# A change to a kernel

A Trainium2 kernel in Tile. Each change is traced through the code before it is run; then its result is given, and at the end why.

## The inputs

From the reference program:

~~~python
kernel_name = 'mk_cond_seq_d2_seqx_r2_ed7e4c'
~~~

The reference program's inputs, by name, type and shape:

~~~text
x: float32 [128, 128, 1024]
itok_B_1_2: int32 [128]
L0_cond_W_down: float32 [3, 1024, 512]
L0_cond_b_down: float32 [3, 512]
L0_cond_W_up: float32 [3, 512, 1024]
L0_cond_b_up: float32 [3, 1024]
L0_cond_gamma: float32 [3, 1024]
L0_cond_beta: float32 [3, 1024]
L1_cond_W_down: float32 [3, 1024, 512]
L1_cond_b_down: float32 [3, 512]
L1_cond_W_up: float32 [3, 512, 1024]
L1_cond_b_up: float32 [3, 1024]
L1_cond_ln_w: float32 [3, 1024]
L1_cond_ln_b: float32 [3, 1024]
~~~

## The kernel

This version passes the check below. Lines that stand in the diff are not repeated here, as marked.

~~~python
import heapq
import itertools
from contextlib import ExitStack
import concourse.bass as bass
import concourse.tile as tile
from concourse import mybir
from concourse.bass import ds, ts
from concourse._compat import with_exitstack
F32 = mybir.dt.float32
I32 = mybir.dt.int32
AF = mybir.ActivationFunctionType
ALU = mybir.AluOpType
ENG = mybir.EngineType
AX = mybir.AxisListType
IN_ORDER = mybir.DependencyInfo(mybir.DependencyClass.NoSync, mybir.DependencyReason.DATA)
P = 128
SQ = 32
NQ = P // SQ
LN_EPS = 1e-05
@with_exitstack
def kernel_body(
    ctx: ExitStack,
    tc: tile.TileContext,
    x: bass.AP,
    itok: bass.AP,
    layers: list,
    out: bass.AP,
):
    nc = tc.nc
    B, S, H = x.shape
    R, _, K = layers[0][0].shape
# ... lines 32 to 38 stand in the diff
    work = ctx.enter_context(tc.tile_pool(name="work", bufs=2))
    small = ctx.enter_context(tc.tile_pool(name="small", bufs=3))
    psum = ctx.enter_context(tc.tile_pool(name="psum", bufs=2, space=bass.MemoryType.PSUM))
    dram = ctx.enter_context(tc.tile_pool(name="mid", bufs=1, space=bass.MemoryType.DRAM))
    NI = NPAIR + 1
    hd = [dram.tile([2, S, K], F32, tag=f"hd{n}", name=f"hd{n}") for n in range(NI)]
    mid = [dram.tile([2, S, H], F32, tag=f"mid{n}", name=f"mid{n}") for n in range(NI)]
# ... lines 46 to 74 stand in the diff
        return t
    def bias_table(v, tag):
        n = v.shape[1] // 2
        t = table(v, tag)
# ... lines 79 to 218 stand in the diff
            engines=engines,
            min_val=0,
# ... lines 221 to 231 stand in the diff
        for s, src in enumerate(srcs):
            n = src.shape[-1] // NQ
            for q in range(NQ):
                nc.sync.dma_start(
                    t[s][ts(q, SQ)], src[:, ts(q, n)].rearrange("(a t) c -> t a c", t=SQ)
                )
    def x_of(layer, n, engine):
        if layer:
            return [mid[n][s] for s in range(2)]
        return [x[ds(i, 1)].rearrange("o s h -> (o s) h") for i in samples(n, engine)]
    def winograd_sums(dst, a):
        half = a.shape[2] // 2
        a11, a12, a21, a22 = (a[:, i, ts(k, half)] for i in range(2) for k in range(2))
        nc.gpsimd.tensor_tensor(dst[:, 1], a11, a21, ALU.subtract)
        nc.gpsimd.tensor_tensor(a21, a21, a22, ALU.add)
        nc.gpsimd.tensor_tensor(dst[:, 0], a21, a11, ALU.subtract)
        nc.gpsimd.tensor_tensor(dst[:, 2], a12, dst[:, 0], ALU.subtract)
    def product(ps, a, w, r, cols, start=False):
        n = a.shape[1]
        for j in range(n):
# ... lines 252 to 258 stand in the diff
            )
    BANKS = {"b": 3, "a": 2, "e": 3}
    def bank(t, tag):
        return psum.tile([P, 512], F32, tag=t, name=f"{t}{tag}", bufs=BANKS[t])
    def seeded(t, tag, bias, r, cols):
        ps = bank(t, tag)
        k = "be".index(t)
# ... lines 266 to 324 stand in the diff
            self.xq = [
                flat("q", 4, f"xq{self.tag}_{s}", H).rearrange("p (a c) -> p a c", a=NQ)
                for s in range(2)
            ]
            quartered(self.xq, x_of(self.layer, self.n, ENG.SP))
        def load_rest(self):
            pass
        def prepare(self):
            self.a = flat("t", 3, "xT" + self.tag).rearrange("p (s j c) -> p s j c", s=2, c=P)
            for s in range(2):
                nc.vector.transpose(
                    self.a[:, s].rearrange("p j (a t) -> p j a t", t=SQ),
                    self.xq[s].rearrange("p a (j i) -> p j a i", i=SQ),
                )
            self.sums = None
            if self.n < NPAIR:
                self.sums = flat("s", 3, "S" + self.tag, 1792)[:, 0:1536].rearrange(
# ... lines 342 to 350 stand in the diff
            return self.h[:, s, ts(k, K // 2)]
        def begin(self, s, k, ps):
            nc.scalar.copy(self.part(s, k), ps[:, 0 : K // 2])
        def end(self, s, k, ps):
            y = self.part(s, k)
            nc.vector.tensor_tensor(y, ps[:, 0 : K // 2], y, ALU.add)
            nc.scalar.activation(y, y, AF.Gelu)
        def whole(self, s, k, ps):
            nc.scalar.activation(self.part(s, k), ps[:, 0 : K // 2], AF.Gelu)
        def finish(self):
            at = 12.5
            return [(at, lambda: nc.scalar.dma_start(hd[self.n].rearrange("s p n -> p s n"), self.h))]
# ... lines 363 to 369 stand in the diff
            self.hq = flat("q", 4, "hq" + self.tag, H).rearrange(
                "p (s a c) -> p s a c", s=2, a=NQ
            )
            quartered([self.hq[:, s] for s in range(2)], [hd[self.n][s] for s in range(2)])
        def load_rest(self):
            self.x = flat("t", 3, "x" + self.tag).rearrange("p (s n) -> p s n", s=2)
            for s, src in enumerate(x_of(self.layer, self.n, ENG.SP)):
                nc.sync.dma_start(self.x[:, s], src)
        def prepare(self):
            both = flat("s", 3, "hT" + self.tag, 1792)
            self.a = both[:, 0:1024].rearrange("p (s j c) -> p s j c", s=2, c=P)
            for s in range(2):
                nc.vector.transpose(
                    self.a[:, s].rearrange("p j (a t) -> p j a t", t=SQ),
                    self.hq[:, s].rearrange("p a (j i) -> p j a i", i=SQ),
                )
            self.sums = None
# ... lines 387 to 393 stand in the diff
        def part(self, s, k):
            return self.x[:, s, ts(k, H // 2)]
        def begin(self, s, k, ps):
            y = self.part(s, k)
            nc.vector.tensor_tensor(y, ps, y, ALU.add)
        def end(self, s, k, ps):
            y = self.part(s, k)
            nc.vector.scalar_tensor_tensor(
                y, ps, 1.0, y, ALU.mult, ALU.add, accum_out=self.stat[:, s, k : k + 1]
            )
        whole = end
# ... lines 405 to 411 stand in the diff
                    "p o n -> p (o n)"
                )
                def squares(s=s, box=box, one=one):
                    part, box["m"], box["v"] = one("part"), one("mean"), one("var")
                    nc.scalar.mul(part, self.stat[:, s], -1.0 / H)
                    m, v = box["m"][:, 0:1], box["v"][:, 0:1]
                    nc.scalar.activation(m, part[:, 0:1], AF.Identity, bias=part[:, 1:2])
                    box["o"] = flat("q", 4, f"o{self.tag}_{s}", H)
                    nc.scalar.activation(box["o"], self.x[:, s], AF.Square, bias=m, accum_out=v)
                    nc.scalar.activation(v, v, AF.Identity, bias=eps, scale=1.0 / H)
                    nc.gpsimd.tensor_tensor(v, v, mhalf[:, 0:1], ALU.pow)
                def scaled(s=s, box=box, row=row):
                    nc.vector.scalar_tensor_tensor(
                        box["o"], self.x[:, s], box["m"][:, 0:1], row(self.ph.gamma), ALU.add, ALU.mult
                    )
                def stored(s=s, box=box, row=row):
                    o, v = box["o"], box["v"][:, 0:1]
                    if s == 0:
                        nc.scalar.mul(o, o, v)
                        nc.gpsimd.tensor_tensor(o, o, row(self.ph.beta), ALU.add)
                    else:
                        nc.vector.scalar_tensor_tensor(o, o, v, row(self.ph.beta), ALU.mult, ALU.add)
                    if self.layer == 0:
                        dst = mid[self.n][s]
                    else:
                        i = reg(perm, 2 * self.n + s, [ENG.SP], B - 1)
                        dst = out[ds(i, 1)].rearrange("o s h -> (o s) h")
                    nc.sync.dma_start(dst, o)
                steps += [(t, squares), (t + 1.3, scaled), (t + 3.1, stored)]
            return steps
    SLOTS = 7
    events = []
# ... lines 444 to 479 stand in the diff
                item = box["item"]
                item.prepare()
                for time, step in item.products() + item.finish():
                    at(base + time, step)
            at(base + (-7.2 if ph is phases[2] and m < 3 else kind.PREPARE), go)
        if k + 1 < len(phases):
            nxt = phases[k + 1]
            if nxt.up:
                at(base - 2 * SLOTS, lambda nxt=nxt: nxt.load_bias("bu"))
                at(base - 2 * SLOTS + 3, nxt.set_bias)
                at(base - 2 * SLOTS, nxt.load_gamma)
                at(base + 2 * SLOTS - 1, nxt.load_beta)
            else:
                at(base + 1.6, lambda nxt=nxt: nxt.load_bias("bu"))
# ... lines 494 to 517 stand in the diff
            issued[i.engine] = i
_INS = [
    "x", "itok_B_1_2",
    "L0_cond_W_down", "L0_cond_b_down", "L0_cond_W_up", "L0_cond_b_up", "L0_cond_gamma", "L0_cond_beta",
    "L1_cond_W_down", "L1_cond_b_down", "L1_cond_W_up", "L1_cond_b_up", "L1_cond_ln_w", "L1_cond_ln_b",
]
def kernel(**inputs):
    import numpy as _np
    import concourse.bacc as _bacc
    import concourse.tile as _tile
    from concourse import mybir as _mybir
    from concourse.bass_utils import run_bass_kernel_spmd as _run
    nc = _bacc.Bacc("TRN2", target_bir_lowering=False, num_devices=1)
    arrays, args = {}, []
    for name in _INS:
        a = _np.ascontiguousarray(inputs[name])
        arrays[f"in_{name}_dram"] = a
        args.append(nc.dram_tensor(f"in_{name}_dram", a.shape, _mybir.dt.from_np(a.dtype), kind="ExternalInput").ap())
    shape = inputs["x"].shape
    out = nc.dram_tensor("out_0_dram", shape, F32, kind="ExternalOutput").ap()
    with _tile.TileContext(nc) as tc:
        kernel_body(tc, args[0], args[1], [args[2:8], args[8:14]], out)
    r = _run(nc, [arrays], core_ids=[0])
    return r.results[0]["out_0_dram"]
~~~

## The check

Each version is built for the chip and then run in the instruction-level simulator with its race detector on. The run must end, and the outputs must be finite and agree with the reference within bounds. A version can fail by a data race, a semaphore race, a deadlock, NaN or inf, wrong values, a read of memory that it has not written, or a refusal by the build. The simulator fills memory that was never written with NaN and refuses most reads of bytes that still belong to an earlier tile. Tile gives a tile its slot at its first write; tiles of one tag take their slots in the order in which the code first writes them, while other ready work may be reordered; a deadlock over slots is found when the kernel is built. The race detector takes semaphore waits and drains, with what follows from them, as order. Queue order serves between TensorE's matmuls and transposes, except in the row-tile case below; on another engine it does not order a compute instruction's write after an earlier compute instruction's read, whatever the distance. It also counts as data races, when nothing orders them, two engines on one PSUM bank and 32-partition quadrant, reads included; two matmuls from different row tiles of one tiling mode into one bank and quadrant; and two Pool instructions in which different Q7 cores both read or both write the same 16 partitions, the cores being counted from each operand's start partition. A wait on an engine's compute instruction covers its earlier compute instructions. Most reads of SBUF or PSUM bytes last written under another tensor's name are refused, padding included.

## Change 1, to the kernel above

~~~diff
--- before.py
+++ after.py
@@ -32,7 +32,6 @@
     assert S == P and B == P and H == 2 * K and R == 3
     NPAIR = (B - R + 1) // 2
     W = H
-    FIRST = ["B11", "B21", "T3", "B22", "T1", "T2", "T4"]
     ORDER = ["B11", "B21", "T2", "T1", "T3", "B22", "T4"]
     const = ctx.enter_context(tc.tile_pool(name="const", bufs=1))
     wpool = ctx.enter_context(tc.tile_pool(name="weights", bufs=1))
@@ -46,29 +45,26 @@
     scratch = {
         (layer, up): {
             t: dram.tile([P, R, W], F32, tag=f"{t}_{layer}{up}", name=f"{t}_{layer}{up}")
-            for t in ("T1", "T2", "T3", "T4")
+            for t in ORDER
         }
         for layer in range(2)
         for up in (0, 1)
     }
     def flat(tag, bufs, name, size=2048):
         return work.tile([P, size], F32, tag=tag, name=name, bufs=bufs)
-    def block_rows(layer, up, name, q, r):
-        w = layers[layer][2 if up else 0]
-        rows, cols = w.shape[1] // NQ, w.shape[2] // 2
-        k, n = int(name[1]) - 1, int(name[2]) - 1
-        src = w[r, ds(q * rows + k * rows // 2, rows // 2), ts(n, cols)]
-        return src.rearrange("(j i) c -> i j c", i=SQ)
-    def load_block(dst, layer, up, name, roles):
-        cols = layers[layer][2 if up else 0].shape[2] // 2
-        for q in range(NQ):
-            for k, r in enumerate(roles):
-                nc.sync.dma_start(
-                    dst[ts(q, SQ), k].rearrange("p (j c) -> p j c", c=cols),
-                    block_rows(layer, up, name, q, r),
-                )
-    def weight_tile(name):
-        return wpool.tile([P, R, W], F32, tag="w", name=name, bufs=8)
+    NSLOT = 8
+    wall = wpool.tile([P, NSLOT, R * W], F32, name="wall")
+    class Block:
+        def __init__(self, slot):
+            self.slot = slot
+            self.v = wall[:, slot].rearrange("p (r n) -> p r n", n=W)
+        def rhs(self, r, j, cols):
+            return self.v[:, ds(r, 1), ts(j, cols)]
+    class Half:
+        def __init__(self, v, half):
+            self.v, self.half = v, half
+        def rhs(self, r, j, cols):
+            return self.v[:, ds(r, 1), j, self.half]
     def table(v, tag):
         t = wpool.tile([P, R, H], F32, tag=tag, name=tag)[:, :, 0 : v.shape[1]]
         nc.scalar.dma_start(t, v.rearrange("(o r) n -> o r n", o=1).to_broadcast((P, R, v.shape[1])))
@@ -79,140 +75,175 @@
         def subtract():
             nc.vector.tensor_tensor(t[:, :, n:], t[:, :, n:], t[:, :, 0:n], ALU.subtract)
         return t, subtract
-    def first_weights():
-        t = {}
-        for name in ("B11", "B21", "B12", "B22"):
-            t[name] = weight_tile(name + "_00")
-            load_block(t[name], 0, 0, name, range(R))
-        return t
-    def first_sums(t):
-        for name in ("T1", "T2", "T4"):
-            t[name] = weight_tile(name + "_00")
+    rows_of = [
+        wall[:, 2 * k : 2 * k + 2]
+        .rearrange("p k n -> p (k n)")
+        .rearrange("p (r j h c) -> p r j h c", r=R, h=2, c=K // 2)
+        for k in range(2)
+    ]
+    def load_rows(k):
+        w = layers[0][0]
         for r in range(R):
-            nc.vector.tensor_tensor(t["T1"][:, r], t["B12"][:, r], t["B11"][:, r], ALU.subtract)
-            nc.vector.tensor_tensor(t["T2"][:, r], t["B22"][:, r], t["T1"][:, r], ALU.subtract)
+            for q in range(NQ):
+                src = w[r, ds(q * H // NQ + k * P, P), :].rearrange("(j i) c -> i j c", i=SQ)
+                nc.scalar.dma_start(
+                    rows_of[k][ts(q, SQ), r].rearrange("p j h c -> p j (h c)"), src
+                )
+    first_weights = {
+        "B11": Half(rows_of[0], 0),
+        "B21": Half(rows_of[1], 0),
+        "B22": Half(rows_of[1], 1),
+        "T3": Half(rows_of[0], 1),
+        "T1": Block(4),
+        "T2": Block(5),
+        "T4": Block(6),
+    }
+    def first_sum(name):
+        b11, b12, b21, b22 = (rows_of[k][:, :, :, h] for k in range(2) for h in range(2))
+        t1, t2, t4 = (
+            first_weights[n].v.rearrange("p r (j c) -> p r j c", c=K // 2) for n in ("T1", "T2", "T4")
+        )
+        o, a, b = {
+            "T1": (t1, b12, b11),
+            "T2": (t2, b22, t1),
+            "T3": (b12, b22, b12),
+            "T4": (t4, b21, t2),
+        }[name]
         for r in range(R):
-            nc.vector.tensor_tensor(t["B12"][:, r], t["B22"][:, r], t["B12"][:, r], ALU.subtract)
-            nc.vector.tensor_tensor(t["T4"][:, r], t["B21"][:, r], t["T2"][:, r], ALU.subtract)
-        t["T3"] = t.pop("B12")
-    def load_later(layer, up, r):
-        u = wpool.tile([P, 3, W], F32, tag="bu", name="sums_u")
-        v = wpool.tile([P, 3, W], F32, tag="gamma", name="sums_v")
-        for k, name in enumerate(("B11", "B12", "B22")):
-            load_block(u[:, k : k + 1], layer, up, name, [r])
-        load_block(v[:, 0:1], layer, up, "B21", [r])
-        return u, v
-    def later_sums(layer, up, r, u, v):
-        nc.vector.tensor_tensor(v[:, 1], u[:, 1], u[:, 0], ALU.subtract)
-        nc.vector.tensor_tensor(v[:, 2], u[:, 2], v[:, 1], ALU.subtract)
-        nc.vector.tensor_tensor(u[:, 1], u[:, 2], u[:, 1], ALU.subtract)
-        nc.vector.tensor_tensor(v[:, 0], v[:, 0], v[:, 2], ALU.subtract)
-        for name, src in (("T1", v[:, 1]), ("T2", v[:, 2]), ("T3", u[:, 1]), ("T4", v[:, 0])):
-            nc.sync.dma_start(scratch[layer, up][name][:, r], src)
-    def load_weight(t, layer, up, name):
-        t[name] = weight_tile(f"{name}_{layer}{up}")
-        if name[0] == "B":
-            load_block(t[name], layer, up, name, range(R))
-        else:
-            nc.sync.dma_start(t[name], scratch[layer, up][name])
+            nc.vector.tensor_tensor(o[:, r], a[:, r], b[:, r], ALU.subtract)
+    class Sums:
+        def __init__(self, layer, up, k):
+            self.w = layers[layer][2 if up else 0]
+            self.cols = self.w.shape[2] // 2
+            self.to = {name: t[:, k] for name, t in scratch[layer, up].items()}
+            self.k = k
+        def rows(self, name, q):
+            rows = self.w.shape[1] // NQ
+            k, n = int(name[1]) - 1, int(name[2]) - 1
+            src = self.w[ds(self.r, 1), ds(q * rows + k * rows // 2, rows // 2), ts(n, self.cols)]
+            return src.rearrange("o (j i) c -> i (o j) c", i=SQ)
+        def form(self, t, q):
+            return t[ts(q, SQ)].rearrange("p (j c) -> p j c", c=self.cols)
+        def load(self):
+            self.r = reg(from_first, self.k, [ENG.SP], R - 1)
+            u = wpool.tile([P, R, H], F32, tag="bu", name="sums_u")
+            v = wpool.tile([P, R, H], F32, tag="gamma", name="sums_v")
+            self.B11, self.B12, self.B22 = (u[:, k] for k in range(3))
+            self.T1, self.T2, self.B21 = (v[:, k] for k in range(3))
+            for name in ("B11", "B12", "B22", "B21"):
+                for q in range(NQ):
+                    nc.sync.dma_start(self.form(getattr(self, name), q), self.rows(name, q))
+        def copy(self, name):
+            for q in range(NQ):
+                nc.sync.dma_start(self.form(self.to[name], q), self.rows(name, q))
+        def sum(self, name):
+            o, a, b = {
+                "T1": (self.T1, self.B12, self.B11),
+                "T2": (self.T2, self.B22, self.T1),
+                "T3": (self.B12, self.B22, self.B12),
+                "T4": (self.B21, self.B21, self.T2),
+            }[name]
+            nc.vector.tensor_tensor(o, a, b, ALU.subtract)
+        def store(self):
+            for name, t in (("T1", self.T1), ("T2", self.T2), ("T3", self.B12), ("T4", self.B21)):
+                nc.sync.dma_start(self.to[name], t)
+    class Phase:
+        def __init__(self, layer, up):
+            self.layer, self.up, self.weights = layer, up, {}
+            self.vectors = layers[layer][3:] if up else layers[layer][1:2]
+        def load_bias(self, tag):
+            self.next_bias, self.subtract = bias_table(self.vectors[0], tag)
+        def set_bias(self):
+            self.subtract()
+            self.bias = self.next_bias
+        def load_gamma(self):
+            self.gamma = table(self.vectors[1], "gamma")
+        def load_beta(self):
+            self.beta = table(self.vectors[2], "beta")
     area = flat("s", 3, "sorting", 1792)
     used = [0]
-    def f32(shape, name):
-        n = 1
-        for k in shape[1:]:
-            n *= k
+    def f32(n):
         piece = area[:, used[0] : used[0] + n]
         used[0] += n
         assert used[0] <= 1152
-        if len(shape) == 3:
-            piece = piece.rearrange("p (a b) -> p a b", b=shape[2])
         return piece
-    def clamped(raw, shape, name):
-        low = f32(shape, name)
-        nc.vector.tensor_scalar(low, raw, float(-R), float(R - 1), ALU.max, ALU.min)
-        wrap = f32(shape, name)
-        nc.vector.tensor_scalar(wrap, low, 0.0, float(R), ALU.is_lt, ALU.mult)
-        nc.vector.tensor_tensor(low, low, wrap, ALU.add)
-        return low
-    raw_row = const.tile([P, B], I32, name="raw_row")
-    nc.sync.dma_start(raw_row, itok.rearrange("(o b) -> o b", o=1).to_broadcast((P, B)))
-    raw_col = const.tile([P, 1], I32, name="raw_col")
-    nc.sync.dma_start(raw_col, itok.rearrange("(b o) -> b o", o=1))
-    weights = first_weights()
+    def counted(o, in0, scalar, op0, in1):
+        n = in0.shape[1]
+        nc.vector.scalar_tensor_tensor(
+            junk[:, 0:n], in0, scalar, in1, op0, ALU.mult, accum_out=o
+        )
+    raw = const.tile([P, B], I32, name="raw")
+    nc.sync.dma_start(raw, itok.rearrange("(o b) -> o b", o=1).to_broadcast((P, B)))
+    load_rows(0)
+    phases = [Phase(layer, up) for layer in range(2) for up in (0, 1)]
+    phases[0].load_bias("beta")
+    load_rows(1)
     iota_i = const.tile([P, B], I32, name="iota_i")
     nc.gpsimd.iota(iota_i, [[1, B]], base=0, channel_multiplier=0)
     iota_c = const.tile([P, 1], I32, name="iota_c")
     nc.gpsimd.iota(iota_c, [[0, 1]], base=0, channel_multiplier=1)
-    iota_row, iota_col = f32([P, B], "iota_row"), f32([P, 1], "iota_col")
-    nc.vector.tensor_copy(iota_row, iota_i)
-    nc.vector.tensor_copy(iota_col, iota_c)
-    mhalf = const.tile([P, 2], F32, name="mhalf")
-    nc.vector.memset(mhalf, -0.5)
-    eps = const.tile([P, 1], F32, name="eps")
-    nc.vector.memset(eps, LN_EPS)
-    role_row = clamped(raw_row, [P, B], "role_row")
-    role_col = clamped(raw_col, [P, 1], "role_col")
-    eq, lower = f32([P, B], "eq"), f32([P, B], "lower")
-    nc.vector.tensor_scalar(eq, role_row, role_col, None, ALU.is_equal)
-    nc.vector.tensor_scalar(lower, iota_row, iota_col, None, ALU.is_lt)
-    nc.vector.tensor_tensor(lower, lower, eq, ALU.mult)
-    rank = f32([P, 1], "rank")
-    nc.vector.tensor_reduce(rank, lower, AX.X, ALU.add)
-    count = f32([P, R], "count")
-    hit = f32([P, B], "hit")
-    for r in range(R):
-        nc.vector.tensor_scalar(hit, role_row, float(r), None, ALU.is_equal)
-        nc.vector.tensor_reduce(count[:, r : r + 1], hit, AX.X, ALU.add)
-    count_i = const.tile([P, R], I32, name="count_i")
-    nc.vector.tensor_copy(count_i, count)
-    odd_i = const.tile([P, R], I32, name="odd_i")
-    nc.vector.tensor_scalar(odd_i, count_i, 1, None, ALU.bitwise_and)
-    odd, even = f32([P, R], "odd"), f32([P, R], "even")
-    nc.vector.tensor_copy(odd, odd_i)
-    nc.vector.tensor_tensor(even, count, odd, ALU.subtract)
-    own = f32([P, 3], "own")
-    nc.vector.memset(own, 0.0)
-    pref = f32([P, R, 3], "pref")
-    nc.vector.memset(pref, 0.0)
-    sel = f32([P, R], "sel")
-    for r in range(R):
-        nc.vector.tensor_copy(pref[:, r, 0:1], even[:, r : r + 1])
-        if r:
-            nc.vector.tensor_tensor(
-                pref[:, r, 1:2], pref[:, r - 1, 1:2], even[:, r - 1 : r], ALU.add
-            )
-            nc.vector.tensor_tensor(
-                pref[:, r, 2:3], pref[:, r - 1, 2:3], odd[:, r - 1 : r], ALU.add
-            )
-        nc.vector.tensor_scalar(sel[:, r : r + 1], role_col, float(r), None, ALU.is_equal)
-        nc.vector.scalar_tensor_tensor(
-            own, pref[:, r], sel[:, r : r + 1], own, ALU.mult, ALU.add
-        )
-    slot, left, move = f32([P, 1], "slot"), f32([P, 1], "left"), f32([P, 1], "move")
-    nc.vector.tensor_tensor(slot, own[:, 1:2], rank, ALU.add)
-    nc.vector.tensor_tensor(left, rank, own[:, 0:1], ALU.is_ge)
-    nc.vector.scalar_tensor_tensor(
-        move, own[:, 2:3], float(B - R + 1), slot, ALU.add, ALU.subtract
-    )
-    nc.vector.scalar_tensor_tensor(slot, move, left, slot, ALU.mult, ALU.add)
-    onehot = f32([P, B], "onehot")
-    nc.vector.tensor_scalar(onehot, iota_row, slot, None, ALU.is_equal)
-    def gathered(col, name):
-        wide = f32([P, SQ], name + "_wide")
-        nc.vector.tensor_copy(wide, col.to_broadcast((P, SQ)))
-        ps = psum.tile([P, 512], F32, tag="a", name=name + "_ps", bufs=2)
-        nc.tensor.matmul(ps[0:SQ, 0:B], wide, onehot, start=True, stop=True)
-        t = const.tile([1, B], I32, name=name)
-        nc.vector.tensor_copy(t, ps[0:1, 0:B])
-        return t
     zero = area[:, 1152:1792]
     nc.gpsimd.memset(zero, 0.0)
     for t in ("b", "e"):
         for k in range(3):
             ps = psum.tile([P, 512], F32, tag=t, name=f"{t}_{k}", bufs=3)
             nc.tensor.matmul(ps, zero[:, 0:P], zero[:, P:640], start=True, stop=True)
-    perm = gathered(iota_col, "perm")
-    role = gathered(role_col, "role")
+    iota_row, iota_col, junk, ones = f32(B), f32(1), f32(B), f32(B)
+    lower, ident, wide = f32(B), f32(B), f32(SQ)
+    mhalf = const.tile([P, 2], F32, name="mhalf")
+    nc.vector.memset(mhalf, -0.5)
+    eps = const.tile([P, 1], F32, name="eps")
+    nc.vector.memset(eps, LN_EPS)
+    nc.vector.memset(ones, 1.0)
+    nc.vector.tensor_copy(iota_row, iota_i)
+    nc.vector.tensor_copy(iota_col, iota_c)
+    nc.vector.tensor_scalar(lower, iota_row, iota_col, None, ALU.is_lt)
+    nc.vector.tensor_scalar(ident, iota_row, iota_col, None, ALU.is_equal)
+    nc.vector.tensor_copy(wide, iota_col.to_broadcast((P, SQ)))
+    role_row, role_col = f32(B), f32(1)
+    nc.vector.tensor_scalar(role_row, raw, float(-R), float(R - 1), ALU.max, ALU.min)
+    nc.vector.tensor_scalar(junk, role_row, 0.0, float(R), ALU.is_lt, ALU.mult)
+    nc.vector.tensor_tensor(role_row, role_row, junk, ALU.add)
+    counted(role_col, role_row, 1.0, ALU.mult, ident)
+    rank, count, odd, even = f32(1), f32(R), f32(R), f32(R)
+    counted(rank, role_row, role_col, ALU.is_equal, lower)
+    for r in range(R):
+        counted(count[:, r : r + 1], role_row, float(r), ALU.is_equal, ones)
+    count_i = const.tile([P, R], I32, name="count_i")
+    nc.vector.tensor_copy(count_i, count)
+    nc.vector.tensor_scalar(count_i, count_i, 1, None, ALU.bitwise_and)
+    nc.vector.tensor_copy(odd, count_i)
+    nc.vector.tensor_tensor(even, count, odd, ALU.subtract)
+    base_, rest, own, slot, left, move = (f32(1) for _ in range(6))
+    counted(base_, iota_row[:, 0:R], role_col, ALU.is_lt, even)
+    counted(rest, iota_row[:, 0:R], role_col, ALU.is_lt, odd)
+    counted(own, iota_row[:, 0:R], role_col, ALU.is_equal, even)
+    nc.vector.tensor_tensor(slot, base_, rank, ALU.add)
+    nc.vector.tensor_tensor(left, rank, own, ALU.is_ge)
+    nc.vector.scalar_tensor_tensor(move, rest, float(B - R + 1), slot, ALU.add, ALU.subtract)
+    nc.vector.scalar_tensor_tensor(slot, move, left, slot, ALU.mult, ALU.add)
+    onehot = f32(B)
+    nc.vector.tensor_scalar(onehot, iota_row, slot, None, ALU.is_equal)
+    def gathered(name):
+        ps = psum.tile([P, 512], F32, tag="a", name=name + "_ps", bufs=2)
+        nc.tensor.matmul(ps[0:SQ, 0:B], wide, onehot, start=True, stop=True)
+        t = const.tile([1, B], I32, name=name)
+        nc.vector.tensor_copy(t, ps[0:1, 0:B])
+        return t, ps[0:1, 0:B]
+    perm, _ = gathered("perm")
+    nc.vector.tensor_copy(wide, role_col.to_broadcast((P, SQ)))
+    role, role_ps = gathered("role")
+    role_f, turn_f = ones[0:1], ident[0:1]
+    nc.vector.tensor_copy(role_f, role_ps)
+    nc.vector.tensor_scalar(turn_f, role_f, role_f[:, 0:1], None, ALU.subtract)
+    nc.vector.tensor_scalar(junk[0:1], turn_f, 0.0, float(R), ALU.is_lt, ALU.mult)
+    place = const.tile([1, B], I32, name="place")
+    nc.vector.tensor_tensor(place, turn_f, junk[0:1], ALU.add)
+    ahead = f32(R)[0:1]
+    nc.vector.tensor_scalar(ahead, iota_row[0:1, 0:R], role_f[:, 0:1], None, ALU.add)
+    nc.vector.tensor_scalar(junk[0:1, 0:R], ahead, float(R), float(-R), ALU.is_ge, ALU.mult)
+    from_first = const.tile([1, R], I32, name="from_first")
+    nc.vector.tensor_tensor(from_first, ahead, junk[0:1, 0:R], ALU.add)
     def reg(t, s, engines, top):
         return nc.values_load(
             t[0:1, s : s + 1],
@@ -221,11 +252,20 @@
             max_val=top,
             skip_runtime_bounds_check_because="computed on the chip, always in this range",
         )
-    def roles(n, engines):
+    def roles(n, engines, t):
         if n < NPAIR:
-            r = reg(role, 2 * n, engines, R - 1)
+            r = reg(t, 2 * n, engines, R - 1)
             return [r, r]
-        return [reg(role, 2 * n + s, engines, R - 1) for s in range(2)]
+        return [reg(t, 2 * n + s, engines, R - 1) for s in range(2)]
+    def set_roles(item, engines):
+        first = item.ph is phases[0]
+        item.rr = roles(item.n, engines + [ENG.PE] * first, role)
+        if first:
+            item.places = item.rr
+        elif item.first_of_phase:
+            item.places = [0, 0]
+        else:
+            item.places = roles(item.n, [ENG.PE], place)
     def samples(n, engine):
         return [reg(perm, 2 * n + s, [engine], B - 1) for s in range(2)]
     def quartered(t, srcs):
@@ -252,7 +292,7 @@
             nc.tensor.matmul(
                 ps[:, 0:cols],
                 a[:, j],
-                w[:, ds(r, 1), ts(j, cols)],
+                w.rhs(r, j, cols),
                 start=start and j == 0,
                 stop=j == n - 1,
                 skip_group_check=True,
@@ -266,59 +306,62 @@
         nc.scalar.copy(ps[:, 0:cols], bias[:, ds(r, 1), ts(k, cols)].rearrange("p o n -> p (o n)"))
         return ps
     def item_products(item, cols):
-        n, a, w, rr, sums = item.n, item.a, item.w, item.rr, item.sums
+        n, a, w, rr, sums = item.n, item.a, item.ph.weights, item.rr, item.sums
         half = a.shape[2] // 2
         A = lambda i, k: a[:, i, ts(k, half)]
         ps = {}
         seed = lambda t, key, r: ps.update({key: seeded(t, item.tag, item.ph.bias, r, cols)})
         if n < NPAIR:
-            r = rr[0]
+            r, place_ = rr[0], item.places[0]
             def s1():
-                product(ps["b"], A(0, 0), w["B11"], r, cols)
+                product(ps["b"], A(0, 0), w["B11"], place_, cols)
                 item.begin(0, 0, ps["b"])
             def s2():
                 ps["a"] = bank("a", item.tag)
-                product(ps["a"], A(0, 1), w["B21"], r, cols, True)
+                product(ps["a"], A(0, 1), w["B21"], place_, cols, True)
                 item.end(0, 0, ps["a"])
             def s3():
-                product(ps["b"], sums[:, 0], w["T2"], r, cols)
+                product(ps["b"], sums[:, 0], w["T2"], place_, cols)
                 item.begin(0, 1, ps["b"])
             def s4():
-                product(ps["e"], A(1, 0), w["T1"], r, cols)
+                product(ps["e"], A(1, 0), w["T1"], place_, cols)
                 item.begin(1, 1, ps["e"])
             def s5():
-                product(ps["b"], sums[:, 1], w["T3"], r, cols)
+                product(ps["b"], sums[:, 1], w["T3"], place_, cols)
                 item.end(1, 1, ps["b"])
             def s6():
-                product(ps["e"], sums[:, 2], w["B22"], r, cols)
+                product(ps["e"], sums[:, 2], w["B22"], place_, cols)
                 item.end(0, 1, ps["e"])
             def s7():
-                product(ps["b"], A(1, 1), w["T4"], r, cols)
+                product(ps["b"], A(1, 1), w["T4"], place_, cols)
                 item.whole(1, 0, ps["b"])
-            steps = [(2 * i, f) for i, f in enumerate((s1, s2, s3, s4, s5, s6, s7))]
-            return steps + [(item.SEED, lambda: seed("b", "b", r)), (1.5, lambda: seed("e", "e", r))]
-        def left_over(s):
-            r = rr[s]
-            def t1():
-                product(ps[s, "b"], A(s, 0), w["B11"], r, cols)
+            t1, t2 = (-4.9, -4.8) if item.early else (0, 2)
+            steps = [(t1, s1), (t2, s2)]
+            steps += [(2 * i, f) for i, f in enumerate((s3, s4, s5, s6, s7), 2)]
+            tb = -5.5 if item.early else item.SEED
+            return steps + [(tb, lambda: seed("b", "b", r)), (1.5, lambda: seed("e", "e", r))]
+        steps = []
+        for s in range(2):
+            r, place_ = rr[s], item.places[s]
+            def t1(s=s, place_=place_):
+                product(ps[s, "b"], A(s, 0), w["B11"], place_, cols)
                 item.begin(s, 1, ps[s, "b"])
-                product(ps[s, "b"], A(s, 1), w["B21"], r, cols)
+            def t2(s=s, place_=place_):
+                product(ps[s, "e"], A(s, 0), w["T1"], place_, cols)
+            def t3(s=s, place_=place_):
+                product(ps[s, "b"], A(s, 1), w["B21"], place_, cols)
                 item.whole(s, 0, ps[s, "b"])
-            def t2():
-                product(ps[s, "e"], A(s, 0), w["T1"], r, cols)
-                product(ps[s, "e"], A(s, 1), w["B22"], r, cols)
+            def t4(s=s, place_=place_):
+                product(ps[s, "e"], A(s, 1), w["B22"], place_, cols)
                 item.end(s, 1, ps[s, "e"])
-            return [
-                (6 * s + item.SEED, lambda: seed("b", (s, "b"), r)),
-                (6 * s - 1, lambda: seed("e", (s, "e"), r)),
-                (6 * s, t1),
-                (6 * s + 3, t2),
-            ]
-        return left_over(0) + left_over(1)
+            steps += [(1.75 * s + 3.5 * i, f) for i, f in enumerate((t1, t2, t3, t4))]
+            steps.append((1.75 * s - 4, lambda s=s, r=r: seed("b", (s, "b"), r)))
+            steps.append((1.5 * s + 0.5, lambda s=s, r=r: seed("e", (s, "e"), r)))
+        return steps
     class Down:
         LOAD, REST, PREPARE, SEED = -11.9, -11.8, -8.8, -4
         def __init__(self, ph, n):
-            self.ph, self.layer, self.n, self.w = ph, ph.layer, n, ph.weights
+            self.ph, self.layer, self.n = ph, ph.layer, n
             layer = ph.layer
             self.tag = f"d{layer}_{n}"
         def load(self):
@@ -342,9 +385,9 @@
                     "p (m j c) -> p m j c", m=3, c=P
                 )
                 winograd_sums(self.sums, self.a)
-            self.rr = roles(self.n, [ENG.PE, ENG.Activation])
+            set_roles(self, [ENG.Activation])
         def products(self):
-            return [(0 if self.n < NPAIR else -0.5, self.first)] + item_products(self, K // 2)
+            return [(-5 if self.early else -0.5, self.first)] + item_products(self, K // 2)
         def first(self):
             self.h = flat("h", 2, "h" + self.tag, K * 2).rearrange("p (s n) -> p s n", s=2)
         def part(self, s, k):
@@ -363,7 +406,7 @@
     class Up:
         LOAD, REST, PREPARE, SEED = -11.5, -7, -5.5, -4
         def __init__(self, ph, n):
-            self.ph, self.layer, self.n, self.w = ph, ph.layer, n, ph.weights
+            self.ph, self.layer, self.n = ph, ph.layer, n
             layer = ph.layer
             self.tag = f"u{layer}_{n}"
         def load(self):
@@ -387,7 +430,7 @@
             if self.n < NPAIR:
                 self.sums = both[:, 1024:1792].rearrange("p (m j c) -> p m j c", m=3, c=P)
                 winograd_sums(self.sums, self.a)
-            self.rr = roles(self.n, [ENG.PE, ENG.DVE, ENG.Pool, ENG.Activation])
+            set_roles(self, [ENG.DVE, ENG.Pool, ENG.Activation])
             self.stat = small.tile([P, 2, 2], F32, tag="stat", name="stat" + self.tag)
         def products(self):
             return item_products(self, H // 2)
@@ -405,7 +448,7 @@
         def finish(self):
             steps = []
             for s in range(2):
-                t = (10.4 if self.n < NPAIR else 6 * s + 3.4) if s == 0 else 12.4
+                t = (10.4, 12.4)[s] if self.n < NPAIR else (10.9, 12.65)[s]
                 one = lambda n: small.tile([P, 2], F32, tag=n, name=n + self.tag, bufs=6)
                 box = {}
                 row = lambda t, s=s: t[:, ds(self.rr[s], 1), :].rearrange(
@@ -444,36 +487,25 @@
     count_ = itertools.count()
     def at(time, step):
         heapq.heappush(events, (time, next(count_), step))
-    class Phase:
-        def __init__(self, layer, up):
-            self.layer, self.up, self.weights = layer, up, {}
-            self.vectors = layers[layer][3:] if up else layers[layer][1:2]
-        def load_bias(self, tag):
-            self.next_bias, self.subtract = bias_table(self.vectors[0], tag)
-        def set_bias(self):
-            self.subtract()
-            self.bias = self.next_bias
-        def load_gamma(self):
-            self.gamma = table(self.vectors[1], "gamma")
-        def load_beta(self):
-            self.beta = table(self.vectors[2], "beta")
-    phases = [Phase(layer, up) for layer in range(2) for up in (0, 1)]
-    phases[0].load_bias("beta")
+    phases[0].weights = first_weights
     phases[0].set_bias()
-    phases[0].weights = weights
-    first_sums(weights)
-    later = [(ph.layer, ph.up, r) for ph in phases[1:] for r in range(R)]
-    sequence = list(range(NPAIR // 2)) + [NPAIR] + list(range(NPAIR // 2, NPAIR))
+    later = [Sums(ph.layer, ph.up, k) for ph in phases[1:] for k in range(R)]
+    left_over_at = NPAIR // 2
+    sequence = list(range(left_over_at)) + [NPAIR] + list(range(left_over_at, NPAIR))
     for k, ph in enumerate(phases):
         for m, n in enumerate(sequence):
             base = SLOTS * (k * NI + m)
             box = {}
             kind = Up if ph.up else Down
             def load(box=box, ph=ph, n=n, kind=kind, m=m):
-                box["item"] = kind(ph, n)
+                item = box["item"] = kind(ph, n)
+                item.first_of_phase = m == 0
+                item.early = ph is phases[0] and m == 1
                 if ph is phases[2] and m == 0:
-                    box["item"].SEED = -0.6
-                box["item"].load()
+                    item.SEED = -0.6
+                if m == left_over_at + 1:
+                    item.SEED = -1.5
+                item.load()
             at(base + kind.LOAD, load)
             at(base + kind.REST, lambda box=box: box["item"].load_rest())
             def go(box=box, base=base):
@@ -494,24 +526,39 @@
                 at(base + 4.2, nxt.set_bias)
                 at(base + SLOTS * NI // 2, lambda nxt=nxt: nxt.load_bias("beta"))
                 at(base + SLOTS * NI // 2 + 3, nxt.set_bias)
-            names = FIRST if k == 0 else ORDER
-            for i, name in enumerate(ORDER):
-                free = 2 * ORDER.index(names[i - 1]) if i else -SLOTS
-                at(
-                    base + free + 0.75,
-                    lambda nxt=nxt, name=name: load_weight(nxt.weights, nxt.layer, nxt.up, name),
-                )
+            if k == 0:
+                places = [(7, -SLOTS), (5, 4), (4, 6), (0, 8), (1, 8), (2, 10), (3, 10)]
+                spare = 6
+            else:
+                slots = [spare] + [ph.weights[name].slot for name in ORDER]
+                places = [(slot, 2 * i - 2) for i, slot in enumerate(slots[:-1])]
+                places[0], spare = (slots[0], -SLOTS), slots[-1]
+            for name, (slot, free) in zip(ORDER, places):
+                nxt.weights[name] = block = Block(slot)
+                def load_part(k, to=block, src=scratch[nxt.layer, nxt.up][name]):
+                    nc.sync.dma_start(to.v[:, k], src[:, k])
+                at(base + free + 0.75, lambda f=load_part: f(0))
+                later_on = 0.8 if free < 0 else SLOTS + 0.75
+                for k_ in range(1, R):
+                    at(base + free + later_on, lambda f=load_part, k_=k_: f(k_))
     for i, job in enumerate(later):
-        uv = []
-        at(SLOTS * (4 + 2 * i) + 0.25, lambda job=job, uv=uv: uv.extend(load_later(*job)))
-        at(SLOTS * (5 + 2 * i) + 0.25, lambda job=job, uv=uv: later_sums(*job, *uv))
+        start = SLOTS * (3 + 3 * i)
+        at(start + 0.25, job.load)
+        for t, name in zip((2.25, 4.25, 6.25), ("B11", "B21", "B22")):
+            at(start + t, lambda job=job, name=name: job.copy(name))
+        for t, name in zip((7.3, 8.8, 10.6, 12.3), ("T1", "T2", "T3", "T4")):
+            at(start + t, lambda job=job, name=name: job.sum(name))
+        at(start + 16.25, job.store)
+    for t, name in zip((-9, 2.3, 4.1, 6.1), ("T1", "T2", "T3", "T4")):
+        at(t, lambda name=name: first_sum(name))
     issued = {}
     traced = nc.cur_bb.bb.instructions
+    done = 0
     while events:
-        step = heapq.heappop(events)[2]
-        before = len(traced)
-        step()
-        for i in traced[before:]:
+        heapq.heappop(events)[2]()
+        new = traced[done:]
+        done = len(traced)
+        for i in new:
             last = issued.get(i.engine)
             if last is not None:
                 tc.add_manual_dep(i, last.name, IN_ORDER, reason="order of the steps")
~~~

### Trace

1. Hunks in order.
 - FIRST goes; scratch now holds all seven ORDER names per phase.
 - The eight rotating "w" tiles become one tile `wall` [P, 8, 3072], viewed through `Block` and `Half`.
 - Layer 0 down weights arrive by `load_rows` on the Activation queue; `first_sum` forms T1 to T4 on Vector.
 - `Sums` replaces load_later and later_sums (tags "bu", "gamma") and adds block copies. `Phase` moves up.
 - Sorting is rewritten inside `area`; `place` and `from_first` are new registers' sources; `gathered` uses PSUM tag "a".
 - `item_products` gets new times for early and left-over items, which touches PSUM tags "b" (3), "a" (2), "e" (3).
 - Down and Up use `set_roles`; norm times change. The loop adds `early`, SEED = -1.5 after the left-over item, slot-based weight loads, and job times.

2. Sizes. The "t" tile of 2048 words is s=2, j, c=128, so j=8, H=1024 and K=512; NPAIR = 126//2 = 63, NI = 64, left_over_at = 31. `wall` takes 8·3·1024·4 = 98304 B, as did eight "w" tiles. Tables take 3·12288 = 36864. Work takes q 16384, t 24576, s 21504, h 8192, together 70656. Sum 205824. Const: raw, iota_i, perm, role, place at 512 are 2560, plus about five 32 B pieces, 160; small about 672. Total 209216 B against about 208 KiB (SBUF page of the Trainium skill). It fits on the printed tiles.

3. Does the sorting area overflow into `zero` at 1152? Pieces: 128+1+128+128 = 385; +128+128+32 = 673; +129 = 802; +10 = 812; +6 = 818; +128 = 946; +3 = 949. It does not. `junk` is written over 0:n before each product is discarded, and `ones`, `ident` and `wide` are written before their first reads.

4. Do the first weights land correctly? `rows_of[k]` is 6144 = 3·4·2·256, so j=4. For q=3, k=1 the source rows start at 768+128 = 896 and run 128, as (j i) with i=32. `Half.rhs` gives [P,1,256], which is the old B block. T3 overwrites b12 at 4.1, after T1 has read it at -9. T2 is formed at 2.3 before s3 at 4, T3 at 4.1 before s5 at 8, T4 at 6.1 before s7 at 12. The early item (base 7) runs only s1 and s2 early, at 2.1 and 2.2, and these need only B11 and B21, both loaded.

5. Early item's resources: `first` is at 7-5 = 2, before s1 at 2.1, so `self.h` exists. Prepare is at 7-8.8 = -1.8. The "a" bank has two buffers: item 0 at 2, item 1 at 2.2, the next at 16. "b": item 0 from -4 to 12, item 1 from 1.5 to 19, item 2 from 10. At 10 three are live, which exactly fills the three banks. Closed.

6. Tag "b" around the left-over item. Let its base be 0 (m=31). Items m=29 and m=30 have bases -14 and -7. Pair items use one "b" tile from `seed("b", "b", r)` to s7, since every step s1, s3, s5, s7 accumulates into `ps["b"]`. With `enumerate((s3, s4, s5, s6, s7), 2)` the last index is 6, so s7 runs at 12.
 - m=29: seed at -18, s7 at -14+12 = -2.
 - m=30: seed at -11, s7 at -7+12 = 5.
 - left-over s=0: seed at `1.75 * s - 4` = -4, last read at 7.
 - left-over s=1: seed at 1.75-4 = -2.25.
 At -2.25 the first three tiles are all unfinished, and `BANKS` gives "b" three buffers.

7. Can the fourth seed be delayed until m=29 finishes? Its first write is `nc.scalar.copy(ps[:, 0:cols], ...)`, an Activation instruction that needs a slot. The slot comes free only when m=29's tile loses its last reader. In a Down phase that reader is `whole(1, 0, ps["b"])`, which is `nc.scalar.activation(self.part(s, k), ps[:, 0 : K // 2], AF.Gelu)`, also Activation, traced at -2. The loop over the heap ends with `tc.add_manual_dep(i, last.name, IN_ORDER, ...)` for the last instruction of the same engine. The Gelu at -2 is thus chained behind the copy at -2.25. The copy waits for the slot, and the slot waits for the Gelu.

8. Could a free slot come from the other two? m=30 ends with its own Gelu at 5, also chained behind the copy. The s=0 tile is read by `item.begin(s, 1, ...)` at 0 and `item.whole(s, 0, ...)` at 7, both on Activation and later. None is released before -2.25. The old left-over seeds were at -4 and 6-4 = 2; by 2 the m=29 tile was done at -2, so the old version had at most three live tiles, not four. The cycle is new and does not depend on input.

9. The item after the left-over seeds "b" at 7-1.5 = 5.5, once m=30 has ended at 5: the two left-over tiles and itself make three. "e": s=0 at 0.5 and s=1 at 2.0, with m=30's "e" until 3, make three; the next at 8.5, with s=0 until 10.5 and s=1 until 12.25, again makes three. These close. In an Up phase the m=29 reader is a Vector instruction, so that wait need not cycle, but phase 0 is a Down phase.

10. Sums and weight loads, briefly. The last job starts at 7·(3+24) = 189 and stores at 205.25, ahead of phase 1's base at 448. Each scratch T tile receives three stores and each B tile three copies, one per turned role k, before `load_part` reads it. Slot order for phase 0: slot 7 is free, 5 (T2) from 4, 4 (T1) from 6, and `rows_of[0]` (0, 1) after T3 at 8, `rows_of[1]` (2, 3) after B22 at 10. These agree with the product times.

11. Weighing. Nothing found earlier stops the build. The slot cycle of steps 6 to 8 lies in phase 0, at m=31, and holds on every schedule because the manual edges fix Activation's order. The build should find the instructions waiting on each other for a "b" bank, so a deadlock is the forecast.

Verdict before the run: it deadlocks (chance of passing: 5 in 100).

### Result

The version deadlocked.

~~~text
DeadlockException: Deadlock detected!
Tile bd0_63_2985 (needed by I-2986, InstTensorCopy from kernel.py::306) is waiting for a slot of tag 'b' of pool 'psum' (bufs=3); all of that tag's slots are held by bd0_29_2827, bd0_30_2906, bd0_63_2978.
Tile xqd0_34_0_3180 (needed by I-3188, InstDMACopy from kernel.py::275) is waiting for a slot of tag 'q' of pool 'work' (bufs=4); all of that tag's slots are held by xqd0_32_0_3031, xqd0_32_1_3032, xqd0_33_0_3106, xqd0_33_1_3107.
If the tiles on a line above must be live at the same time, raise bufs= for their tag or give some of them another tag.
  line 585, in kernel: with _tile.TileContext(nc) as tc:
~~~

## Trying a fix

Steps 6 to 8 found this fault. The message's first line is their cycle: bd0_63_2985 is the seed at -2.25; bd0_29_2827, bd0_30_2906 and bd0_63_2978 hold bufs=3. The `q` line likely follows. The second seed must come after -2 and before its product at 1.75.

~~~diff
--- before.py
+++ after.py
@@ -356,5 +356,5 @@
                 item.end(s, 1, ps[s, "e"])
             steps += [(1.75 * s + 3.5 * i, f) for i, f in enumerate((t1, t2, t3, t4))]
-            steps.append((1.75 * s - 4, lambda s=s, r=r: seed("b", (s, "b"), r)))
+            steps.append((2.5 * s - 4, lambda s=s, r=r: seed("b", (s, "b"), r)))
             steps.append((1.5 * s + 0.5, lambda s=s, r=r: seed("e", (s, "e"), r)))
         return steps
~~~

The second seed moves to -1.5, behind the Gelu at -2, so three `b` tiles are live; the next seed, at 5.5, follows the release at 5. It still precedes its matmul at 1.75. Counts of `e` and `h` stay within their buffers. In Up phases, `t` is tight: 13.95 against a load at 14. The remaining risk is a race or wrong value that the failed build hid. Chance of passing: 77 in 100.

The patched version passed the check.

The run confirms that the build completes and the check passes; the patched version was not run on a chip. The patch cures the cycle and keeps the change, giving up 0.75 of the second seed's lead. "The second seed must come after -2" is too strong: with it at -2.25, moving the s=0 seed between -2 and its product at 0 would also leave three live tiles.

## Why change 1 failed

The deciding rule is that a tile takes its slot at its first write, combined with the engine order that `tc.add_manual_dep(i, last.name, IN_ORDER, ...)` fixes. A write traced ahead of the reader that frees its slot, on the same engine, cannot be moved behind it.

Before the change, the second left-over seed stood at 6-4 = 2, after the Gelu at -2, so a slot was free for it.

On a chip. The build stops while the instructions are being ordered, so no program exists and nothing reaches a chip.

The trace in hindsight. Steps 6 to 8 hold and decide the case: step 6 counts the fourth "b" tile, step 7 closes the cycle through the Activation order, and step 8 rules out an earlier slot. The message's second line, on tag 'q', was not predicted. The patched version passes with the 'q' loads untouched, so that line was a consequence.

To carry over. When a change moves the time of a tile's first write or last use in a kernel that pins each engine's order, count the live tiles of that tag at each first write. If they exceed `bufs`, check whether the reader that would free a slot is ordered after the waiting write, either on the same engine or through a chain of other instructions.
